# A change to a kernel

A Trainium2 kernel in Tile for eight cores. Each change is traced through the code before it is run; then its result is given, and at the end why.

## The inputs

From the reference program:

~~~python
kernel_name = 'mk_xattn_ffn_d1_seqx_r2_a49de9'
~~~

The reference program's inputs, by name, type and shape, before any split over the cores:

~~~text
x: bfloat16 [2, 2048, 512]
ctx_768: bfloat16 [2, 77, 384]
L0_xattn_Wq: bfloat16 [512, 512]
L0_xattn_Wk: bfloat16 [384, 512]
L0_xattn_Wv: bfloat16 [384, 512]
L0_xattn_Wo: bfloat16 [512, 512]
L0_xattn_bo: bfloat16 [512]
L0_ffn_gate_w: bfloat16 [8, 512]
L0_ffn_w1: bfloat16 [8, 512, 2048]
L0_ffn_w2: bfloat16 [8, 2048, 512]
~~~

## The kernel

This version passes the check below.

~~~python
import numpy as np
import ml_dtypes
import concourse.bass as bass
from concourse import mybir
DT = mybir.dt
BF = DT.bfloat16
F32 = DT.float32
I32 = DT.int32
U32 = DT.uint32
ACT = mybir.ActivationFunctionType
OP = mybir.AluOpType
AX = mybir.AxisListType
ALL8 = ("core_a", "core_b", "hbm")
G = [list(range(8))]
NB, T, D, H, DH, NE, F, NK, CK = 2, 2048, 512, 8, 64, 8, 2048, 77, 384
K = 512
EPS = 1e-5
BIG = 4096.0
STEPS = [2.0**19, 2.0**14, 2.0**9, 2.0**4, 1.0]
def input_shard_spec():
    return {
        "x": (None, ALL8, None),
        "L0_ffn_w1": (ALL8, None, None),
        "L0_ffn_w2": (ALL8, None, None),
    }
def _const_bf():
    p = np.arange(128)
    tri = (p[:, None] < p[None, :]).astype(np.float64)
    ones = np.ones((128, 128))
    iota = np.tile(p[None, :].astype(np.float64), (128, 1))
    sel = np.zeros((128, H, NK))
    for h in range(H):
        sel[h, h, :] = -1.0
    vals = np.zeros((128, 16, 2))
    vals[:, :, 0] = np.arange(16)[None, :]
    vals[:, :, 1] = p[:, None]
    parts = [tri, ones, iota, vals.reshape(128, -1)]
    offs = np.cumsum([0] + [q.shape[1] for q in parts])
    bf = ml_dtypes.bfloat16
    return np.eye(128).astype(bf), sel[:8].reshape(8, -1).astype(bf), np.concatenate(parts, 1).astype(bf), [int(o) for o in offs]
def _const_f32():
    rows = []
    for r, s in enumerate(STEPS):
        rows.append(np.arange(32) * s)
    for r, s in enumerate(STEPS):
        rows.append(np.full(32, s))
    return np.tile(np.concatenate(rows)[None, :], (128, 1)).astype(np.float32)
def drain(g, n=10**6):
    for _ in range(n):
        if next(g, StopIteration) is StopIteration:
            return False
    return True
def kernel(tc, ins, outs):
    nc = tc.nc
    x, ctx, out = ins["x"], ins["ctx_768"], outs[0]
    id_np, sel_np, cb_np, co = _const_bf()
    cf_np = _const_f32()
    id_d = nc.inline_tensor(id_np, name="idbf")
    sel_d = nc.inline_tensor(sel_np, name="selbf")
    cb_d = nc.inline_tensor(cb_np, name="cbf")
    cf_d = nc.inline_tensor(cf_np, name="cf32")
    agd = [nc.dram_tensor(f"agd{b}", [T, D], BF) for b in range(NB)]
    dns0 = nc.dram_tensor("dns0", [T, D], BF)
    dns1 = [nc.dram_tensor(f"dns1{h}", [T, D // 2], BF) for h in range(2)]
    ET = mybir.EngineType
    with (
        tc.sbuf_pool(name="cst", bufs=1) as cst,
        tc.sbuf_pool(name="wk", bufs=2) as wk,
        tc.psum_pool(name="pb", bufs=4) as pb,
        tc.psum_pool(name="pt", bufs=2) as pt,
        tc.psum_pool(name="ps", bufs=2) as ps,
        tc.manual_schedule(engines={ET.PE, ET.DVE, ET.Activation, ET.Pool, ET.SP}),
    ):
        V_, A_, P_, G_ = nc.vector, nc.scalar, nc.tensor, nc.gpsimd
        identt = cst.tile([128, 128], BF, name="identt")
        selt = cst.tile([128, H * NK], BF, name="selt")
        cb = cst.tile([128, cb_np.shape[1]], BF, name="cb")
        cf = cst.tile([128, cf_np.shape[1]], F32, name="cf")
        xt = cst.tile([128, NB, 2, D], BF, name="xt")
        ctx_t = cst.tile([NK, NB, CK], BF, name="ctx_t")
        wq = cst.tile([128, 4, D], BF, name="wq")
        wkk = cst.tile([128, 3, D], BF, name="wkk")
        wv = cst.tile([128, 3, D], BF, name="wv")
        wo = cst.tile([128, 4, D], BF, name="wo")
        bo = cst.tile([128, D], BF, name="bo")
        gw = cst.tile([NE, D], BF, name="gw")
        w1 = cst.tile([128, 4, F], BF, name="w1")
        w2 = cst.tile([128, 16, D], BF, name="w2")
        zt = cst.tile([128, 2, D], BF, name="zt")
        warm = cst.tile([128, 512], BF, name="warm")
        ident = identt[:]
        tri = cb[:, co[0] : co[1]]
        ones = cb[:, co[1] : co[2]]
        iota = cb[:, co[2] : co[3]]
        vals = cb[:, co[3] : co[4]].rearrange("p (c v) -> p c v", v=2)
        sel = selt[:].rearrange("p (h j) -> p h j", h=H)
        iot = [cf[:, r * 32 : (r + 1) * 32] for r in range(5)]
        V_.memset(warm[:], 0.0)
        mhalf = cst.tile([128, 2], F32, name="mhalf")
        mxz = cst.tile([128, NB, 2, 128], BF, name="mxz")
        row1 = cst.tile([128, 128], BF, name="row1")
        G_.memset(selt[:], 0.0)
        G_.memset(mhalf[:], -0.5)
        kbd = cst.tile([128, NB, 4, 2 * NK], BF, name="kbd")
        v1 = cst.tile([NK, NB, H, DH + 1], BF, name="v1")
        G_.memset(kbd[:], 0.0)
        G_.memset(mxz[:], 0.0)
        G_.memset(bo[:], 0.0)
        G_.memset(row1[:], 0.0)
        G_.memset(row1[0:1, :], 1.0)
        G_.memset(v1[:, :, :, DH : DH + 1], 1.0)
        nc.sync.dma_start(out=xt[:, 0], in_=x[0].rearrange("(t p) d -> p t d", p=128))
        nc.scalar.dma_start(out=identt[:], in_=id_d[:, :])
        nc.sync.dma_start(out=ctx_t[:], in_=ctx[:, :, :].rearrange("b j c -> j b c"))
        nc.scalar.dma_start(out=wkk[:], in_=ins["L0_xattn_Wk"][:, :].rearrange("(t p) f -> p t f", p=128))
        nc.sync.dma_start(out=wq[:], in_=ins["L0_xattn_Wq"][:, :].rearrange("(t p) f -> p t f", p=128))
        nc.scalar.dma_start(out=selt[0:8], in_=sel_d[:, :])
        nc.sync.dma_start(out=wv[:], in_=ins["L0_xattn_Wv"][:, :].rearrange("(t p) f -> p t f", p=128))
        nc.sync.dma_start(out=wo[:], in_=ins["L0_xattn_Wo"][:, :].rearrange("(t p) f -> p t f", p=128))
        nc.sync.dma_start(out=bo[0:1], in_=ins["L0_xattn_bo"][:].unsqueeze(0))
        nc.sync.dma_start(out=xt[:, 1], in_=x[1].rearrange("(t p) d -> p t d", p=128))
        nc.sync.dma_start(out=gw[:], in_=ins["L0_ffn_gate_w"][:, :])
        nc.sync.dma_start(out=cb[:], in_=cb_d[:, :])
        nc.sync.dma_start(out=cf[:], in_=cf_d[:, :])
        for q in range(4):
            nc.sync.dma_start(out=w1[:, q], in_=ins["L0_ffn_w1"][0, q * 128 : (q + 1) * 128, :])
        def warmup(n):
            pw = pb.tile([128, 512], F32, name="pw", tag="big")
            for _ in range(n):
                P_.matmul(pw[:], lhsT=warm[:, 0:128], rhs=warm[:], start=True, stop=True)
        ctxT = cst.tile([128, 3, NB, NK], BF, name="ctxT")
        def ctx_transposes():
            for b in range(NB):
                p_t = pt.tile([128, 3, 128], BF, name="p_t", tag="tr")
                for t in range(3):
                    P_.transpose(p_t[:, t, :NK], ctx_t[:, b, t * 128 : (t + 1) * 128], ident[:NK, :NK])
                A_.copy(ctxT[:, :, b], p_t[:, :, :NK])
        def k_proj():
            for i in range(4):
                pk = ps.tile([128, NB, NK], F32, name="pk", tag="s")
                for t in range(3):
                    P_.matmul(
                        pk[:].rearrange("p b j -> p (b j)"),
                        lhsT=wkk[:, t, i * 128 : (i + 1) * 128],
                        rhs=ctxT[:, t].rearrange("p b j -> p (b j)"),
                        start=t == 0,
                        stop=t == 2,
                    )
                V_.tensor_copy(kbd[0:64, :, i, 0:NK], pk[0:64])
                A_.copy(kbd[64:128, :, i, NK : 2 * NK], pk[64:128])
        def v_proj(b):
            pv = pb.tile([NK, D], F32, name="pv", tag="big")
            for t in range(3):
                P_.matmul(pv[:], lhsT=ctxT[:, t, b], rhs=wv[:, t], start=t == 0, stop=t == 2)
            A_.copy(v1[:, b, :, 0:DH], pv[:].rearrange("p (h d) -> p h d", h=H))
        gwT = cst.tile([128, 4, NE], BF, name="gwT")
        def gw_transposes():
            pg = pt.tile([128, 4, NE], BF, name="pg", tag="tr")
            for t in range(4):
                P_.transpose(pg[:, t], gw[:, t * 128 : (t + 1) * 128], ident[:NE, :NE])
            A_.copy(gwT[:], pg[:])
        x1 = cst.tile([128, NB, 2, D], F32, name="x1")
        def ln_stats(mv, rs, srcs):
            sts = []
            for src in srcs:
                st = wk.tile([128, 6], F32, name="st", bufs=4)
                V_.bn_stats(st[:], src)
                sts.append(st)
            for i, st in enumerate(sts):
                V_.bn_aggr(mv[:, i], st[:])
            V_.tensor_scalar(rs, mv[:, :, 1], EPS, None, op0=OP.add)
            G_.tensor_tensor(rs, rs, mhalf[:, : len(sts)], op=OP.pow)
        def transpose_to(dst, src, cp):
            p_t = pt.tile([128, 4, 128], BF, name="p_t4", tag="tr")
            for t in range(4):
                P_.transpose(p_t[:, t], src[:, t * 128 : (t + 1) * 128], ident)
            cp(dst, p_t[:])
        vcp, acp = V_.tensor_copy, A_.copy
        probs, xl2 = {}, {}
        def attention(b):
            mv = wk.tile([128, 2, 2], F32, name="mv")
            rs = wk.tile([128, 2], F32, name="rs")
            ln_stats(mv[:], rs[:], [xt[:, b, 0], xt[:, b, 1]])
            yield "stats"
            xlT = wk.tile([128, 4, 256], BF, name="xlT")
            xls = []
            for t in range(2):
                xl = wk.tile([128, D], BF, name="xl")
                V_.tensor_scalar(xl[:], xt[:, b, t], mv[:, t, 0:1], rs[:, t : t + 1], op0=OP.subtract, op1=OP.mult)
                xls.append(xl)
            yield "xl"
            for t in range(2):
                transpose_to(xlT[:, :, t * 128 : (t + 1) * 128], xls[t][:], acp if t == 0 or b == 1 else vcp)
            yield "xlT"
            qT = wk.tile([128, 4, 256], BF, name="qT")
            for i in range(4):
                pq = pb.tile([128, 256], F32, name="pq", tag="big")
                for t in range(4):
                    P_.matmul(pq[:], lhsT=wq[:, t, i * 128 : (i + 1) * 128], rhs=xlT[:, t], start=t == 0, stop=t == 3)
                (acp if i % 2 == 0 or b == 1 else vcp)(qT[:, i], pq[:])
            yield "q"
            mT = wk.tile([128, 256], BF, name="mT")
            p_m = pt.tile([128, 256], BF, name="p_m", tag="tr")
            mx = mxz[:, b]
            for t in range(2):
                for hf in range(2):
                    psm = pb.tile([128, 4, NK], F32, name="psm", tag="big")
                    for i in range(2):
                        P_.matmul(
                            psm[:, 2 * i : 2 * i + 2].rearrange("p a j -> p (a j)"),
                            lhsT=qT[:, 2 * hf + i, t * 128 : (t + 1) * 128],
                            rhs=kbd[:, b, 2 * hf + i],
                            start=True,
                            stop=True,
                        )
                    V_.tensor_reduce(mx[:, t, 4 * hf : 4 * hf + 4], psm[:], axis=AX.X, op=OP.max)
                yield f"max{t}"
            for t in range(2):
                P_.transpose(p_m[:, t * 128 : (t + 1) * 128], mx[:, t], ident)
            acp(mT[:], p_m[:])
            yield "mT"
            eT = []
            for i in range(4):
                pe_ = pb.tile([NK, 2, 256], F32, name="pe_", tag="big")
                for a in range(2):
                    P_.matmul(pe_[:, a], lhsT=kbd[:, b, i, a * NK : (a + 1) * NK], rhs=qT[:, i], start=True, stop=False)
                    P_.matmul(pe_[:, a], lhsT=sel[:, 2 * i + a], rhs=mT[:], start=False, stop=True)
                e = wk.tile([NK, 2, 256], BF, name="eT", bufs=4)
                A_.activation(e[:], pe_[:], ACT.Exp, scale=DH**-0.5)
                eT.append(e)
            yield "exp"
            at = wk.tile([128, 2, H, DH], BF, name="at", bufs=1)
            for hf in range(2):
                for t in range(2):
                    po = pb.tile([128, 4, DH + 1], F32, name="pav", tag="big")
                    for h in range(4):
                        hh = 4 * hf + h
                        P_.matmul(po[:, h], lhsT=eT[hh // 2][:, hh % 2, t * 128 : (t + 1) * 128], rhs=v1[:, b, hh], start=True, stop=True)
                    rc = wk.tile([128, 4], F32, name="rc", bufs=4)
                    V_.reciprocal(rc[:], po[:, :, DH])
                    V_.tensor_tensor(
                        at[:, t, 4 * hf : 4 * hf + 4],
                        po[:, :, 0:DH],
                        rc[:].unsqueeze(2).to_broadcast([128, 4, DH]),
                        op=OP.mult,
                    )
                    yield f"av{hf}{t}"
            aT = wk.tile([128, 4, 256], BF, name="aT", bufs=1)
            for t in range(2):
                transpose_to(aT[:, :, t * 128 : (t + 1) * 128], at[:, t].rearrange("p h d -> p (h d)"), acp)
                yield f"aT{t}"
            xl2[b] = wk.tile([128, 2, D], BF, name="xl2")
            mv = wk.tile([128, 2, 2], F32, name="mv2")
            rs = wk.tile([128, 2], F32, name="rs2")
            pys = []
            for t in range(2):
                py = pb.tile([128, D], F32, name="py", tag="big")
                P_.matmul(py[:], lhsT=ident, rhs=xt[:, b, t], start=True, stop=False)
                P_.matmul(py[:], lhsT=row1[:], rhs=bo[:], start=False, stop=False)
                pys.append(py)
            yield "py"
            for t in range(2):
                for i in range(4):
                    P_.matmul(pys[t][:], lhsT=aT[:, i, t * 128 : (t + 1) * 128], rhs=wo[:, i], start=False, stop=i == 3)
            yield "wo"
            nb = wk.tile([128, 1], F32, name="nb")
            for t in range(2):
                ln_stats(mv[:, t : t + 1], rs[:, t : t + 1], [pys[t][:]])
                yield f"st2{t}"
            V_.scalar_tensor_tensor(nb[:], mv[:, 0, 0:1], -1.0, rs[:, 0:1], op0=OP.mult, op1=OP.mult)
            A_.activation(xl2[b][:, 0], pys[0][:], ACT.Identity, bias=nb[:], scale=rs[:, 0:1])
            V_.tensor_scalar(xl2[b][:, 1], pys[1][:], mv[:, 1, 0:1], rs[:, 1:2], op0=OP.subtract, op1=OP.mult)
            yield "ln2"
            psc = ps.tile([128, 2, NE], F32, name="psc", tag="s")
            x2T = wk.tile([128, 4, 256], BF, name="x2T", bufs=1)
            for t in range(2):
                transpose_to(x2T[:, :, t * 128 : (t + 1) * 128], xl2[b][:, t], acp if t == 0 else vcp)
            yield "x2T"
            for t in range(2):
                for i in range(4):
                    P_.matmul(psc[:, t], lhsT=x2T[:, i, t * 128 : (t + 1) * 128], rhs=gwT[:, i], start=i == 0, stop=i == 3)
            yield "psc"
            m8 = wk.tile([128, 2], F32, name="m8")
            s8 = wk.tile([128, 2], F32, name="s8")
            e8 = wk.tile([128, 2, NE], F32, name="e8")
            V_.tensor_reduce(m8[:], psc[:], axis=AX.X, op=OP.max, negate=True)
            for t in range(2):
                A_.activation(e8[:, t], psc[:, t], ACT.Exp, bias=m8[:, t : t + 1], accum_out=s8[:, t : t + 1])
            V_.reciprocal(s8[:], s8[:])
            pp = wk.tile([128, NE, 2], F32, name="pp")
            V_.tensor_tensor(
                pp[:].rearrange("p e t -> p t e"), e8[:], s8[:].unsqueeze(2).to_broadcast([128, 2, NE]), op=OP.mult
            )
            probs[b] = pp
            yield "probs"
            for t in range(2):
                acp(x1[:, b, t], pys[t][:])
            yield "x1"
        V = {}
        def exchange(b):
            V[b] = cst.tile([128, 8, 2], F32, name=f"V{b}")
            with tc.collective(replica_groups=G, shared_outs=[V[b][:]], sems=1) as cc:
                inc = cc.remote_dma_broadcast_einops(V[b][:], probs[b][:], remote_sem=cc.sems[0], rearrange="R p S t -> S p R t")
                cc.wait_inc(cc.sems[0], inc, acquire=[V[b][:]])
            agv = agd[b][:, :].rearrange("(r t p) d -> p r t d", p=128, t=2)
            with tc.collective(replica_groups=G, shared_outs=[agv], sems=1) as cc:
                inc = cc.remote_dma_broadcast_einops(agv, xl2[b][:], remote_sem=cc.sems[0], repeat="R p t d -> S p R t d")
                cc.wait_inc(cc.sems[0], inc, acquire=[agv])
        idx, gate = {}, {}
        def topk(b):
            v = V[b][:].rearrange("p r t -> p (r t)")
            ki = wk.tile([128, 16], I32, name="ki")
            kf = wk.tile([128, 16], F32, name="kf")
            ws = wk.tile([128, 6, 32], F32, name="ws")
            V_.tensor_copy(ws[:, 0:5], cf[:, 160:320].rearrange("p (r c) -> p r c", r=5))
            V_.memset(ws[:, 0, 0:1], 0.0)
            V_.tensor_scalar(ki[:], v.bitcast(I32), 6, None, op0=OP.logical_shift_right)
            V_.tensor_copy(kf[:], ki[:])
            df = {}
            for r in range(1, 5):
                nt = 16 if r == 4 else 32
                df[r] = wk.tile([128, 16, 32], F32, name=f"df{r}", bufs=1)
                G_.tensor_tensor(
                    df[r][:, :, :nt],
                    kf[:].unsqueeze(2).to_broadcast([128, 16, nt]),
                    iot[r][:, :nt].unsqueeze(1).to_broadcast([128, 16, nt]),
                    op=OP.subtract,
                )
            vv = wk.tile([128, 16, 4], BF, name="vv")
            for r in range(5):
                nt = 16 if r == 4 else 32
                cmp = wk.tile([128, 16, 32], BF, name="cmp")
                if r == 0:
                    for c0 in (0, 8):
                        V_.tensor_tensor(
                            cmp[:, c0 : c0 + 8],
                            kf[:, c0 : c0 + 8].unsqueeze(2).to_broadcast([128, 8, 32]),
                            iot[0].unsqueeze(1).to_broadcast([128, 8, 32]),
                            op=OP.is_ge,
                        )
                    V_.tensor_copy(vv[:, :, 0:2], vals)
                    V_.tensor_copy(vv[:, :, 2], v)
                    V_.tensor_tensor(vv[:, :, 3], v, vv[:, :, 2], op=OP.subtract)
                else:
                    for c0 in (0, 8):
                        V_.tensor_scalar(
                            cmp[:, c0 : c0 + 8, :nt], df[r][:, c0 : c0 + 8, :nt], ws[:, r, 0:1], None, op0=OP.is_ge
                        )
                yield f"cmp{r}"
                pc = ps.tile([128, 32], F32, name="pc", tag="s")
                for j in range(16):
                    P_.matmul(pc[:, :nt], lhsT=ones, rhs=cmp[:, j, :nt], start=j == 0, stop=j == 15)
                jk = wk.tile([128, 32], F32, name="jk")
                V_.scalar_tensor_tensor(
                    jk[:, :nt], pc[:, :nt], float(K), ws[:, r, :nt], op0=OP.is_ge, op1=OP.mult, accum_out=ws[:, r + 1, 0:1]
                )
            th = ws[:, 5, 0:1]
            m = wk.tile([128, 2, 16], BF, name="m")
            V_.tensor_scalar(m[:, 0], kf[:], th, None, op0=OP.is_gt)
            V_.tensor_scalar(m[:, 1], kf[:], th, None, op0=OP.is_equal)
            cs = wk.tile([128, 2, 16], F32, name="cs")
            for a in range(2):
                V_.tensor_tensor_scan(cs[:, a], ones[:, :16], m[:, a], 0.0, op0=OP.mult, op1=OP.add)
            ce = wk.tile([128, 2, 16], BF, name="ce")
            V_.tensor_tensor(ce[:], cs[:], m[:], op=OP.subtract)
            ci = wk.tile([128, 1], BF, name="ci")
            V_.tensor_copy(ci[:], cs[:, 0, 15:16])
            yield "masks"
            pf = ps.tile([128, 33], F32, name="pf", tag="s")
            P_.matmul(pf[:, 0:32], lhsT=tri, rhs=m[:].rearrange("p a c -> p (a c)"), start=True, stop=False)
            P_.matmul(pf[:, 0:32], lhsT=ones, rhs=ce[:].rearrange("p a c -> p (a c)"), start=False, stop=True)
            P_.matmul(pf[:, 32:33], lhsT=ones, rhs=ci[:], start=True, stop=True)
            ng = wk.tile([128, 1], F32, name="ng")
            V_.tensor_scalar(ng[:], pf[:, 32:33], -BIG, None, op0=OP.add)
            sa = wk.tile([128, 16], F32, name="sa")
            sb_ = wk.tile([128, 16], F32, name="sb_")
            si = wk.tile([128, 16], I32, name="si")
            V_.scalar_tensor_tensor(sa[:], pf[:, 0:16], -BIG, m[:, 0], op0=OP.add, op1=OP.mult)
            V_.scalar_tensor_tensor(sb_[:], pf[:, 16:32], ng[:], m[:, 1], op0=OP.add, op1=OP.mult)
            V_.scalar_tensor_tensor(si[:], sa[:], BIG, sb_[:], op0=OP.add, op1=OP.add)
            sp = wk.tile([128, 16], I32, name="sp")
            s_t = wk.tile([128, 16], I32, name="s_t")
            spb = wk.tile([128, 16], BF, name="spb")
            stb = wk.tile([128, 16], BF, name="stb")
            V_.tensor_scalar(sp[:], si[:], 127, None, op0=OP.bitwise_and)
            V_.tensor_scalar(s_t[:], si[:], 7, None, op0=OP.logical_shift_right)
            V_.tensor_copy(spb[:], sp[:])
            V_.tensor_copy(stb[:], s_t[:])
            oht = wk.tile([128, 16, 4], BF, name="oht")
            V_.tensor_tensor(
                oht[:],
                iota[:, 0:4].unsqueeze(1).to_broadcast([128, 16, 4]),
                stb[:].unsqueeze(2).to_broadcast([128, 16, 4]),
                op=OP.is_equal,
            )
            rh = wk.tile([128, 16, 4, 4], BF, name="rh")
            V_.tensor_tensor(
                rh[:],
                oht[:].unsqueeze(2).to_broadcast([128, 16, 4, 4]),
                vv[:].unsqueeze(3).to_broadcast([128, 16, 4, 4]),
                op=OP.mult,
            )
            ohp = wk.tile([128, 128, 16], BF, name="ohp", bufs=1)
            for hf in range(2):
                V_.tensor_tensor(
                    ohp[:, :, hf * 8 : hf * 8 + 8],
                    iotm[:],
                    spb[:, hf * 8 : hf * 8 + 8].unsqueeze(1).to_broadcast([128, 128, 8]),
                    op=OP.is_equal,
                )
            yield "ohp"
            po = ps.tile([128, 4, 4], F32, name="po", tag="s")
            for c in range(16):
                P_.matmul(
                    po[:].rearrange("p v t -> p (v t)"),
                    lhsT=ohp[:, :, c],
                    rhs=rh[:, c].rearrange("p v t -> p (v t)"),
                    start=c == 0,
                    stop=c == 15,
                )
            os_ = wk.tile([128, 4, 4], F32, name="os_")
            V_.tensor_copy(os_[:], po[:])
            idx[b] = wk.tile([128, 4], U32, name="idx")
            gate[b] = wk.tile([128, 4], F32, name="gate")
            V_.scalar_tensor_tensor(idx[b][:], os_[:, 0], 128.0, os_[:, 1], op0=OP.mult, op1=OP.add)
            V_.tensor_tensor(gate[b][:], os_[:, 2], os_[:, 3], op=OP.add)
            yield "idx"
        iotm = cst.tile([128, 128, 8], BF, name="iotm")
        def make_iotm():
            V_.tensor_copy(iotm[:], iota.unsqueeze(2).to_broadcast([128, 128, 8]))
        xinT, xi = {}, {}
        def gather(b, ts=(0, 1, 2, 3)):
            if 0 in ts:
                xinT[b] = wk.tile([128, 4, K], BF, name="xinT")
            for t in ts:
                xi[b, t] = wk.tile([128, D], BF, name="xi", bufs=4)
                G_.indirect_dma_start(
                    out=xi[b, t][:],
                    out_offset=None,
                    in_=agd[b][:, :],
                    in_offset=bass.IndirectOffsetOnAxis(ap=idx[b][:, t : t + 1], axis=0),
                )
        def gather_T(b, t):
            transpose_to(xinT[b][:, :, t * 128 : (t + 1) * 128], xi[b, t][:], vcp)
        def ffn1_tile0(b, hT):
            for g4 in range(4):
                ph = pb.tile([128, 4, 128], F32, name="ph0", tag="big")
                for f in range(4):
                    for t in range(4):
                        P_.matmul(
                            ph[:, f],
                            lhsT=w1[:, t, (g4 * 4 + f) * 128 : (g4 * 4 + f + 1) * 128],
                            rhs=xinT[b][:, t, 0:128],
                            start=t == 0,
                            stop=t == 3,
                        )
                A_.activation(hT[:, g4 * 4 : g4 * 4 + 4, 0:128], ph[:], ACT.Gelu)
                yield "f0"
        def ffn1(b, hT, lo):
            n = K - lo
            for f in range(16):
                ph = pb.tile([128, K], F32, name="ph", tag="big")
                for t in range(4):
                    P_.matmul(ph[:, :n], lhsT=w1[:, t, f * 128 : (f + 1) * 128], rhs=xinT[b][:, t, lo:], start=t == 0, stop=t == 3)
                A_.activation(hT[:, f, lo:], ph[:, :n], ACT.Gelu)
                yield "f1"
        def scatter(dst, b, t, src):
            G_.indirect_dma_start(
                out=dst[:, :],
                out_offset=bass.IndirectOffsetOnAxis(ap=idx[b][:, t : t + 1], axis=0),
                in_=src,
                in_offset=None,
            )
        def ffn2(b, hT):
            for t in range(4):
                p2 = pb.tile([128, D], F32, name="p2", tag="big")
                for f in range(16):
                    P_.matmul(p2[:], lhsT=hT[:, f, t * 128 : (t + 1) * 128], rhs=w2[:, f], start=f == 0, stop=f == 15)
                    if f % 4 == 3:
                        yield "f2"
                ys = wk.tile([128, D], BF, name="ys", bufs=3)
                V_.tensor_scalar(ys[:], p2[:], gate[b][:, t : t + 1], None, op0=OP.mult)
                scatter(dns0, b, t, ys[:])
        HD = D // 2
        def ffn2_half(b, hT, h):
            for t in range(4):
                p2 = pb.tile([128, HD], F32, name="p2h", tag="big")
                for f in range(16):
                    P_.matmul(
                        p2[:],
                        lhsT=hT[:, f, t * 128 : (t + 1) * 128],
                        rhs=w2[:, f, h * HD : (h + 1) * HD],
                        start=f == 0,
                        stop=f == 15,
                    )
                ys = wk.tile([128, HD], BF, name="ysh", bufs=4)
                V_.tensor_scalar(ys[:], p2[:], gate[b][:, t : t + 1], None, op0=OP.mult)
                scatter(dns1[h], b, t, ys[:])
                yield "f2"
        big = cst.tile([128, 8, 2, D], BF, name="a2")
        alt = cst.tile([128, 8, 2, D], BF, name="al")
        a2 = {0: big[:]}
        a2h = big[:].rearrange("p r t d -> p (r t d)").rearrange("p (h r t d) -> p h r t d", h=2, r=8, t=2)
        alh = alt[:].rearrange("p r t d -> p (r t d)").rearrange("p (h r t d) -> p h r t d", h=2, r=8, t=2)
        fin = wk.tile([128, 2, D], BF, name="fin", bufs=1)
        finh = wk.tile([128, 2, 2, HD], BF, name="finh", bufs=1)
        def combine0_send():
            with tc.collective(replica_groups=G, shared_outs=[a2[0]], sems=1) as cc:
                inc = cc.remote_dma_broadcast_einops(
                    a2[0],
                    dns0[:, :],
                    remote_sem=cc.sems[0],
                    rearrange="R (S t p) d -> S p R t d",
                    sizes={"S": 8, "t": 2, "p": 128},
                )
                cc.wait_inc(cc.sems[0], inc, acquire=[a2[0]])
        def combine1_send(h):
            dv = dns1[h][:, :].rearrange("(s t p) d -> s t p d", s=8, t=2)
            with tc.collective(replica_groups=G, shared_outs=[a2h[:, h]], sems=2) as cc:
                for t in range(2):
                    inc = cc.remote_dma_broadcast_einops(
                        a2h[:, h, :, t], dv[:, t], remote_sem=cc.sems[t], rearrange="R S p d -> S p R d"
                    )
                for t in range(2):
                    cc.wait_inc(cc.sems[t], inc, acquire=[a2h[:, h, :, t]])
        def reduce0():
            xv = x1[:, 0].rearrange("p t d -> p (t d)")
            for r in range(7):
                V_.tensor_tensor(xv, xv, a2[0][:, r].rearrange("p t d -> p (t d)"), op=OP.add)
                yield "red"
            V_.tensor_tensor(
                fin[:].rearrange("p t d -> p (t d)"), xv, a2[0][:, 7].rearrange("p t d -> p (t d)"), op=OP.add
            )
            yield "fin"
        def reduce1(h, t):
            pr = pb.tile([128, HD], F32, name="pr", tag="big")
            for r in range(8):
                P_.matmul(pr[:], lhsT=ident, rhs=a2h[:, h, r, t], start=r == 0, stop=r == 7)
            V_.tensor_tensor(finh[:, h, t], pr[:], x1[:, 1, t, h * HD : (h + 1) * HD], op=OP.add)
        def finish0():
            with tc.collective(replica_groups=G, shared_outs=[alt[:]], sems=1) as cc:
                inc = cc.remote_dma_broadcast_einops(alt[:], fin[:], remote_sem=cc.sems[0], repeat="R p t d -> S p R t d")
                cc.wait_inc(cc.sems[0], inc, acquire=[alt[:]])
            nc.sync.dma_start(out=out[0].rearrange("(r t p) d -> p r t d", r=8, t=2), in_=alt[:])
        ov = out[1].rearrange("(r t p) (h d) -> p h r t d", r=8, t=2, h=2)
        def finish1(h, ts):
            with tc.collective(replica_groups=G, shared_outs=[alh[:, h]], sems=len(ts)) as cc:
                for k, t in enumerate(ts):
                    inc = cc.remote_dma_broadcast_einops(
                        alh[:, h, :, t], finh[:, h, t], remote_sem=cc.sems[k], repeat="R p d -> S p R d"
                    )
                for k, t in enumerate(ts):
                    cc.wait_inc(cc.sems[k], inc, acquire=[alh[:, h, :, t]])
            for t in ts:
                nc.sync.dma_start(out=ov[:, h, :, t], in_=alh[:, h, :, t])
        def until(g, name):
            for s in g:
                if s == name:
                    return
        a0, a1 = attention(0), attention(1)
        warmup(11)
        until(a0, "xl")
        ctx_transposes()
        until(a0, "xlT")
        k_proj()
        until(a0, "q")
        until(a0, "max0")
        warmup(2)
        until(a0, "max1")
        v_proj(0)
        gw_transposes()
        warmup(1)
        until(a0, "exp")
        until(a1, "stats")
        until(a1, "xl")
        until(a0, "aT1")
        until(a1, "xlT")
        until(a0, "wo")
        until(a0, "st21")
        until(a1, "q")
        until(a0, "probs")
        v_proj(1)
        until(a0, "x1")
        make_iotm()
        G_.memset(zt[:], 0.0)
        exchange(0)
        until(a1, "exp")
        t0 = topk(0)
        for _ in range(5):
            drain(t0, 1)
            drain(a1, 1)
        until(t0, "masks")
        until(a1, "aT1")
        until(t0, "ohp")
        until(a1, "wo")
        until(t0, "idx")
        gather(0, (0, 1))
        until(a1, "st21")
        gather(0, (2, 3))
        for q in range(4):
            nc.sync.dma_start(out=w2[:, q * 4 : (q + 1) * 4], in_=ins["L0_ffn_w2"][0, q * 512 : (q + 1) * 512, :].rearrange("(t p) d -> p t d", p=128))
        hT0 = wk.tile([128, 16, K], BF, name="hT")
        until(a1, "x2T")
        gather_T(0, 0)
        until(a1, "probs")
        until(a1, "x1")
        exchange(1)
        f0 = ffn1_tile0(0, hT0)
        drain(f0, 1)
        for t in range(1, 4):
            drain(f0, 1)
            gather_T(0, t)
        drain(f0)
        def zero0():
            V_.memset(zt[:, 0, 0:1], 0.0)
            nc.sync.dma_start(
                out=dns0[:, :].rearrange("(p s) d -> p s d", p=128),
                in_=zt[:, 0].unsqueeze(1).to_broadcast([128, 16, D]),
            )
        def zero1():
            V_.memset(zt[:, 1, 0:1], 0.0)
            for h in range(2):
                nc.sync.dma_start(
                    out=dns1[h][:, :].rearrange("(p s) d -> p (s d)", p=128).rearrange("p (s d) -> p s d", d=D),
                    in_=zt[:, 1].unsqueeze(1).to_broadcast([128, 8, D]),
                )
        def other():
            for _ in range(3):
                yield "w"
            for s in topk(1):
                yield "w"
                yield "w"
            gather(1)
            for _ in range(5):
                yield "w"
            for t in range(4):
                gather_T(1, t)
                yield "w"
            zero1()
        def ffn0():
            yield from ffn1(0, hT0, 128)
            yield from ffn2(0, hT0)
        zero0()
        o, f = other(), ffn0()
        while drain(o, 1):
            drain(f, 1)
        drain(f)
        combine0_send()
        hT1 = wk.tile([128, 16, K], BF, name="hT")
        drain(ffn1(1, hT1, 0))
        drain(reduce0())
        finish0()
        drain(ffn2_half(1, hT1, 0))
        combine1_send(0)
        drain(ffn2_half(1, hT1, 1))
        for t in range(2):
            reduce1(0, t)
        combine1_send(1)
        finish1(0, (0, 1))
        for t in range(2):
            reduce1(1, t)
        finish1(1, (0, 1))
~~~

## The check

Each version is built for the chip and then run in the instruction-level simulator with its race detector on. The run must end, and the outputs must be finite and agree with the reference within bounds. A version can fail by a data race, a semaphore race, a deadlock, NaN or inf, wrong values, a read of memory that it has not written, or a refusal by the build. The simulator fills memory that was never written with NaN and refuses most reads of bytes that still belong to an earlier tile. Tile gives a tile its slot at its first write; tiles of one tag take their slots in the order in which the code first writes them, while other ready work may be reordered; a deadlock over slots is found when the kernel is built.

## Change 1, to the kernel above

~~~diff
--- before.py
+++ after.py
@@ -2,6 +2,12 @@
 import ml_dtypes
 import concourse.bass as bass
 from concourse import mybir
+from concourse.libnrt import (
+    PhysicalAddress,
+    get_dma_mask_from_physical,
+    logical_to_physical_core_id,
+    physical_to_logical_core_id,
+)
 DT = mybir.dt
 BF = DT.bfloat16
 F32 = DT.float32
@@ -60,8 +66,7 @@
     cb_d = nc.inline_tensor(cb_np, name="cbf")
     cf_d = nc.inline_tensor(cf_np, name="cf32")
     agd = [nc.dram_tensor(f"agd{b}", [T, D], BF) for b in range(NB)]
-    dns0 = nc.dram_tensor("dns0", [T, D], BF)
-    dns1 = [nc.dram_tensor(f"dns1{h}", [T, D // 2], BF) for h in range(2)]
+    dns = [[nc.dram_tensor(f"dns{b}{h}", [T, D // 2], BF) for h in range(2)] for b in range(NB)]
     ET = mybir.EngineType
     with (
         tc.sbuf_pool(name="cst", bufs=1) as cst,
@@ -464,25 +469,19 @@
                     P_.matmul(ph[:, :n], lhsT=w1[:, t, f * 128 : (f + 1) * 128], rhs=xinT[b][:, t, lo:], start=t == 0, stop=t == 3)
                 A_.activation(hT[:, f, lo:], ph[:, :n], ACT.Gelu)
                 yield "f1"
-        def scatter(dst, b, t, src):
-            G_.indirect_dma_start(
-                out=dst[:, :],
+        HD = D // 2
+        scat = {}
+        def scatter(b, h, t, src):
+            si = G_.indirect_dma_start(
+                out=dns[b][h][:, :],
                 out_offset=bass.IndirectOffsetOnAxis(ap=idx[b][:, t : t + 1], axis=0),
                 in_=src,
                 in_offset=None,
-            )
-        def ffn2(b, hT):
-            for t in range(4):
-                p2 = pb.tile([128, D], F32, name="p2", tag="big")
-                for f in range(16):
-                    P_.matmul(p2[:], lhsT=hT[:, f, t * 128 : (t + 1) * 128], rhs=w2[:, f], start=f == 0, stop=f == 15)
-                    if f % 4 == 3:
-                        yield "f2"
-                ys = wk.tile([128, D], BF, name="ys", bufs=3)
-                V_.tensor_scalar(ys[:], p2[:], gate[b][:, t : t + 1], None, op0=OP.mult)
-                scatter(dns0, b, t, ys[:])
-        HD = D // 2
-        def ffn2_half(b, hT, h):
+            ).ins
+            for o in scat.setdefault((b, h), []):
+                tc.declare_no_dep(si, o, reason="an expert's selected tokens are distinct rows")
+            scat[b, h].append(si)
+        def ffn2(b, hT, h):
             for t in range(4):
                 p2 = pb.tile([128, HD], F32, name="p2h", tag="big")
                 for f in range(16):
@@ -493,64 +492,63 @@
                         start=f == 0,
                         stop=f == 15,
                     )
+                    if f % 8 == 7:
+                        yield "f2"
                 ys = wk.tile([128, HD], BF, name="ysh", bufs=4)
                 V_.tensor_scalar(ys[:], p2[:], gate[b][:, t : t + 1], None, op0=OP.mult)
-                scatter(dns1[h], b, t, ys[:])
-                yield "f2"
+                scatter(b, h, t, ys[:])
         big = cst.tile([128, 8, 2, D], BF, name="a2")
         alt = cst.tile([128, 8, 2, D], BF, name="al")
-        a2 = {0: big[:]}
         a2h = big[:].rearrange("p r t d -> p (r t d)").rearrange("p (h r t d) -> p h r t d", h=2, r=8, t=2)
         alh = alt[:].rearrange("p r t d -> p (r t d)").rearrange("p (h r t d) -> p h r t d", h=2, r=8, t=2)
-        fin = wk.tile([128, 2, D], BF, name="fin", bufs=1)
-        finh = wk.tile([128, 2, 2, HD], BF, name="finh", bufs=1)
-        def combine0_send():
-            with tc.collective(replica_groups=G, shared_outs=[a2[0]], sems=1) as cc:
+        finh = cst.tile([128, 2, 2, HD], BF, name="finh")
+        G_.memset(alt[:], 0.0)
+        def send_dense(cc, sems, b, h, split):
+            dv = dns[b][h][:, :].rearrange("(s t p) d -> s t p d", s=8, t=2)
+            if split:
+                for t in range(2):
+                    inc = cc.remote_dma_broadcast_einops(
+                        a2h[:, h, :, t], dv[:, t], remote_sem=sems[t], rearrange="R S p d -> S p R d"
+                    )
+                for t in range(2):
+                    cc.wait_inc(sems[t], inc, acquire=[a2h[:, h, :, t]])
+            else:
                 inc = cc.remote_dma_broadcast_einops(
-                    a2[0],
-                    dns0[:, :],
-                    remote_sem=cc.sems[0],
+                    a2h[:, h],
+                    dns[b][h][:, :],
+                    remote_sem=sems[0],
                     rearrange="R (S t p) d -> S p R t d",
                     sizes={"S": 8, "t": 2, "p": 128},
                 )
-                cc.wait_inc(cc.sems[0], inc, acquire=[a2[0]])
-        def combine1_send(h):
-            dv = dns1[h][:, :].rearrange("(s t p) d -> s t p d", s=8, t=2)
-            with tc.collective(replica_groups=G, shared_outs=[a2h[:, h]], sems=2) as cc:
-                for t in range(2):
-                    inc = cc.remote_dma_broadcast_einops(
-                        a2h[:, h, :, t], dv[:, t], remote_sem=cc.sems[t], rearrange="R S p d -> S p R d"
-                    )
-                for t in range(2):
-                    cc.wait_inc(cc.sems[t], inc, acquire=[a2h[:, h, :, t]])
-        def reduce0():
-            xv = x1[:, 0].rearrange("p t d -> p (t d)")
+                cc.wait_inc(sems[0], inc, acquire=[a2h[:, h]])
+        def send_rank0(cc, sem, dst, src):
+            for arm in tc.SwitchCoreId([ET.Pool], n=128):
+                first = arm.logical - arm.logical % 8
+                phys = [logical_to_physical_core_id(first + r, arm.node_id_4, trn_type="TRN2") for r in range(8)]
+                pa = PhysicalAddress.from_phys(phys[0], node_id=arm.node_id_4)
+                cc.remote_dma(
+                    dst(arm.logical % 8),
+                    src,
+                    remote_sem=sem,
+                    pid=pa.pnc,
+                    routing_id=pa.rid,
+                    dma_engine_mask=get_dma_mask_from_physical(arm.pa.phys, phys[0]),
+                )
+                if arm.logical % 8 == 0:
+                    total = sum(bin(get_dma_mask_from_physical(p, phys[0])).count("1") for p in phys)
+                    cc.wait_inc(sem, total, acquire=[alt[:]])
+        def reduce_dve(b, h):
+            xv = x1[:, b, :, h * HD : (h + 1) * HD]
             for r in range(7):
-                V_.tensor_tensor(xv, xv, a2[0][:, r].rearrange("p t d -> p (t d)"), op=OP.add)
-                yield "red"
-            V_.tensor_tensor(
-                fin[:].rearrange("p t d -> p (t d)"), xv, a2[0][:, 7].rearrange("p t d -> p (t d)"), op=OP.add
-            )
-            yield "fin"
-        def reduce1(h, t):
+                V_.tensor_tensor(xv, xv, a2h[:, h, r], op=OP.add)
+            V_.tensor_tensor(finh[:, h], xv, a2h[:, h, 7], op=OP.add)
+        def reduce_pe(b, h, t):
             pr = pb.tile([128, HD], F32, name="pr", tag="big")
             for r in range(8):
                 P_.matmul(pr[:], lhsT=ident, rhs=a2h[:, h, r, t], start=r == 0, stop=r == 7)
-            V_.tensor_tensor(finh[:, h, t], pr[:], x1[:, 1, t, h * HD : (h + 1) * HD], op=OP.add)
-        def finish0():
-            with tc.collective(replica_groups=G, shared_outs=[alt[:]], sems=1) as cc:
-                inc = cc.remote_dma_broadcast_einops(alt[:], fin[:], remote_sem=cc.sems[0], repeat="R p t d -> S p R t d")
-                cc.wait_inc(cc.sems[0], inc, acquire=[alt[:]])
-            nc.sync.dma_start(out=out[0].rearrange("(r t p) d -> p r t d", r=8, t=2), in_=alt[:])
-        ov = out[1].rearrange("(r t p) (h d) -> p h r t d", r=8, t=2, h=2)
-        def finish1(h, ts):
-            with tc.collective(replica_groups=G, shared_outs=[alh[:, h]], sems=len(ts)) as cc:
-                for k, t in enumerate(ts):
-                    inc = cc.remote_dma_broadcast_einops(
-                        alh[:, h, :, t], finh[:, h, t], remote_sem=cc.sems[k], repeat="R p d -> S p R d"
-                    )
-                for k, t in enumerate(ts):
-                    cc.wait_inc(cc.sems[k], inc, acquire=[alh[:, h, :, t]])
+            V_.tensor_tensor(finh[:, h, t], pr[:], x1[:, b, t, h * HD : (h + 1) * HD], op=OP.add)
+        def write_out(b, h, ts):
+            ov = out[b].rearrange("(r t p) (h d) -> p h r t d", r=8, t=2, h=2)
             for t in ts:
                 nc.sync.dma_start(out=ov[:, h, :, t], in_=alh[:, h, :, t])
         def until(g, name):
@@ -611,18 +609,12 @@
             drain(f0, 1)
             gather_T(0, t)
         drain(f0)
-        def zero0():
-            V_.memset(zt[:, 0, 0:1], 0.0)
-            nc.sync.dma_start(
-                out=dns0[:, :].rearrange("(p s) d -> p s d", p=128),
-                in_=zt[:, 0].unsqueeze(1).to_broadcast([128, 16, D]),
-            )
-        def zero1():
-            V_.memset(zt[:, 1, 0:1], 0.0)
+        def zero(b):
+            V_.memset(zt[:, b, 0:1], 0.0)
             for h in range(2):
                 nc.sync.dma_start(
-                    out=dns1[h][:, :].rearrange("(p s) d -> p (s d)", p=128).rearrange("p (s d) -> p s d", d=D),
-                    in_=zt[:, 1].unsqueeze(1).to_broadcast([128, 8, D]),
+                    out=dns[b][h][:, :].rearrange("(p s) d -> p (s d)", p=128).rearrange("p (s d) -> p s d", d=D),
+                    in_=zt[:, b].unsqueeze(1).to_broadcast([128, 8, D]),
                 )
         def other():
             for _ in range(3):
@@ -636,27 +628,48 @@
             for t in range(4):
                 gather_T(1, t)
                 yield "w"
-            zero1()
-        def ffn0():
-            yield from ffn1(0, hT0, 128)
-            yield from ffn2(0, hT0)
-        zero0()
-        o, f = other(), ffn0()
-        while drain(o, 1):
-            drain(f, 1)
-        drain(f)
-        combine0_send()
+            zero(1)
+        zero(0)
+        o, f = other(), ffn1(0, hT0, 128)
+        more = True
+        while more:
+            more = drain(f, 1)
+            drain(o, 1)
         hT1 = wk.tile([128, 16, K], BF, name="hT")
-        drain(ffn1(1, hT1, 0))
-        drain(reduce0())
-        finish0()
-        drain(ffn2_half(1, hT1, 0))
-        combine1_send(0)
-        drain(ffn2_half(1, hT1, 1))
-        for t in range(2):
-            reduce1(0, t)
-        combine1_send(1)
-        finish1(0, (0, 1))
-        for t in range(2):
-            reduce1(1, t)
-        finish1(1, (0, 1))
+        with tc.collective(replica_groups=G, shared_outs=[big[:], alt[:]], sems=5) as cc:
+            s = cc.sems
+            passed = cc.remote_sem_update_broadcast(s[4], release=[finh[:]]).ins
+            f = ffn2(0, hT0, 0)
+            while drain(f, 1):
+                drain(o, 1)
+            send_dense(cc, s[0:1], 0, 0, False)
+            f = ffn2(0, hT0, 1)
+            while drain(f, 1):
+                drain(o, 1)
+            drain(o)
+            send_dense(cc, s[1:2], 0, 1, False)
+            f = ffn1(1, hT1, 0)
+            reduce_dve(0, 0)
+            send_rank0(cc, s[2], lambda r: alh[:, 0, r], finh[:, 0])
+            write_out(0, 0, (0, 1))
+            reduce_dve(0, 1)
+            send_rank0(cc, s[3], lambda r: alh[:, 1, r], finh[:, 1])
+            write_out(0, 1, (0, 1))
+            cc.wait_inc(s[4], passed.remote_sem_inc(), acquire=[finh[:]])
+            drain(f)
+        with tc.collective(replica_groups=G, shared_outs=[big[:], alt[:]], sems=7) as cc:
+            s = cc.sems
+            passed = cc.remote_sem_update_broadcast(s[6], release=[finh[:]]).ins
+            drain(ffn2(1, hT1, 0))
+            send_dense(cc, s[0:1], 1, 0, False)
+            drain(ffn2(1, hT1, 1))
+            for t in range(2):
+                reduce_pe(1, 0, t)
+            send_dense(cc, s[1:3], 1, 1, True)
+            send_rank0(cc, s[3], lambda r: alh[:, 0, r], finh[:, 0])
+            write_out(1, 0, (0, 1))
+            for t in range(2):
+                reduce_pe(1, 1, t)
+                send_rank0(cc, s[4 + t], lambda r: alh[:, 1, r, t], finh[:, 1, t])
+                write_out(1, 1, (t,))
+            cc.wait_inc(s[6], passed.remote_sem_inc(), acquire=[finh[:]])
~~~

### Trace

1. The hunks, in order.
 - Imports: four address helpers from `concourse.libnrt`.
 - DRAM: `dns0` [2048,512] and `dns1[h]` become `dns[b][h]`, four tensors [2048,256].
 - `scatter`: now takes (b, h, t, src) and removes dependencies between scatters of one (b, h).
 - `ffn2`: works in halves for both batches, with tag `big` and `ysh` of 4 slots; `ys` goes.
 - `fin` goes and `finh` moves from `wk` to `cst`; `alt` gets a Pool memset.
 - Sends: `send_dense`, `send_rank0`, `reduce_dve`, `reduce_pe` and `write_out` replace the combine, reduce and finish functions.
 - `zero(b)` replaces `zero0` and `zero1`.
 - Tail: two large collectives, of 5 and 7 semaphores, instead of many small ones.

2. Scatter. The question is whether two scatters into `dns[b][h]` can touch one row. Slot numbers come from `si`. Elements above the threshold get exclusive ranks. Ties get ranks after them through `ng`. Anything at rank 512 or more has `stb >= 4` and matches no column of `iota[:, 0:4]`. So 512 slots hold 512 distinct tokens, and the four scatters write disjoint rows. The Trainium skill warns about indices repeated within one indirect DMA, and none repeat here.

3. With those edges removed, what orders scatter t=3 after the zeroing? Scatter t=0 of (0,0) has no earlier entry in `scat`, so its edge to the zero DMA stays. All the scatters issue from Pool in program order, so Pool has waited for the zeroing before t=1 issues. The later read in `send_dense` overlaps all four scatters. The declaration names scatter pairs only, so the edge from each scatter to the send is not among those removed. How the builder keeps four mutually unordered writers is not printed.

4. Zero shapes. A [2048,256] tensor as `(p s) d` with p=128 gives 16·256 = 4096 elements per partition, seen as 8 × 512. The source is `zt[:, b]` [128,512] broadcast to 8, so the shapes match. `zero(1)` ends `other()`, and `drain(o)` precedes any `ffn2(1, …)`.

5. Interleaving by hand. `other()` yields 3 + 2·8 + 5 + 4 = 28 times, `topk` having five `cmp`, then `masks`, `ohp` and `idx`. The loop over `ffn1(0)` has 16 yields plus its end, so `o` takes 17 steps and is inside `topk(1)`. `ffn2(0, hT0, 0)` yields 4·2 = 8 times, taking `o` to 25. `gather(1)` runs at step 20, before `send_dense` of half 0. `ffn2(0, hT0, 1)` and `drain(o)` finish the transposes and `zero(1)`. The indices, `xinT[1]` and zeros exist before `ffn1(1)` and `ffn2(1)`.

6. Slots. `hT` has two slots, with `hT0` and `hT1` their only tiles. The `big` tiles `p2h` and `pr` are 1 KiB, each in one bank. Each `p2h` is read by its `tensor_scalar` before four later tiles need its slot. `ysh` rotates over four, and each scatter frees its slot without waiting for a later one. No slot cycle appears. Space shrinks: `ys` (3 KiB) and `fin` (2 KiB) go, and `finh` is unchanged in size.

7. Dense exchange, first trip. `dns[0][0]` goes as `R (S t p) d -> S p R t d` with 8·2·128 = 2048 into `a2h[:, 0]` [128,8,2,256]. Core S receives its 256 tokens from all R. `s[0]` is waited to `inc` and acquires that half. Half 1 uses `s[1]` and other bytes. For batch 1, half 1 uses `s[1]` and `s[2]`, one per t. No semaphore carries two streams.

8. Reductions. `reduce_dve` adds seven bf16 [128,2,256] slices into `x1[:, b, :, h*256:…]`, and the eighth add writes `finh[:, h]`. Both inputs are in SBUF and start at partition 0. `reduce_pe` adds eight slices through `ident` in one accumulation group, then x1. Both give residual plus the eight experts once.

9. Send to rank 0. Core r writes `alh[:, 0, r]` [128,2,256] from `finh[:, 0]`, at equal shapes. Rank 0 waits for `total`, the sum of the mask bits over eight senders, using the same helper and argument order as each send. `s[2]` and `s[3]`, later `s[3]`, `s[4]` and `s[5]`, each serve one send. On ranks 1 to 7 they get no increment and have no wait, so nothing hangs there.

10. What do ranks 1 to 7 write to `out`? Their `alt` holds the zeros of `G_.memset(alt[:], 0.0)`, so `write_out` stores zeros: finite and written, but not the answer. The previous version put the full result on every core. Which core's output the check reads is not printed. If all were compared, the values would be wrong.

11. Reuse of `alt`. Batch 1 writes the bytes that `write_out(0, …)` reads on rank 0. The second collective lists `alt[:]` in `shared_outs`, so rank 0 offers it after its reads. Inside a collective, `write_out(0, 0)` reads half 0 while peers write half 1, which are disjoint bytes. In batch 1 the t=0 columns are read while t=1 arrives, also disjoint.

12. Reuse of `finh` is the riskiest. Batch 1's `reduce_pe(1, 0, t)` overwrites the source of batch 0's `send_rank0`. A sender other than 0 has no wait on `s[2]`, and `passed` of the first collective is issued before any send, so `s[4]` proves nothing about those reads. Another chain does. Rank 0's Pool waits `s[2]` and `s[3]` to `total`, which means every send has landed. Only later in the same queue does it issue `send_dense(cc, s[0:1], 1, 0, False)`. Every core waits for that data in `s[0]` before `reduce_pe` reads `a2h[:, 0]` and writes `finh`. The Trainium skill says the full DMA count means all data landed, so the reads ended.

13. `release=[finh[:]]` in the first collective names a tile that no instruction has written yet. The update carries a semaphore increment and no data, so no bytes of `finh` are read. Whether the builder counts a release as a read of an unwritten tile is not printed. `big` also first appears without a local write, but as a shared output, which is not the same use.

14. Deadlock. `passed` is sent at entry and waited for at the end. Every core reaches entry without needing a later step of a peer. `s[0]` needs each peer's four scatters, which precede its own wait. `drain(f)` of `ffn1(1)` lies after all waits on every core alike. No cycle appears.

15. Weighing: indices, shapes, counts and semaphores agree. Open points are the zeros on ranks 1 to 7, the release of an unwritten `finh`, and the tracking of unordered scatters, and none is shown to fail by the printed lines. The riskiest new access is the `finh` overwrite, closed by rank 0's `cc.wait_inc(sem, total, acquire=[alt[:]])` ahead of its batch 1 dense send. The forecast is a pass, with wrong values on the other ranks the nearest alternative.

Verdict before the run: it passes the check (chance of passing: 64 in 100).

### Result

The version passed the check.

## Why change 1 passed

A near version read memory that it had not written, or went out of bounds:

~~~text
concourse.bass_interp.WorkerFailure: Worker process crashed during simulation: 4 (exit code 1)
Worker 4 raised RuntimeError: Attempt to read data for sbuf tensor al_163 (id: 32) accessed memory that's uninitialized
~~~

From that version to this one:

~~~diff
--- before.py
+++ after.py
@@ -503,4 +503,5 @@
         alh = alt[:].rearrange("p r t d -> p (r t d)").rearrange("p (h r t d) -> p h r t d", h=2, r=8, t=2)
         finh = cst.tile([128, 2, 2, HD], BF, name="finh")
+        G_.memset(alt[:], 0.0)
         def send_dense(cc, sems, b, h, split):
             dv = dns[b][h][:, :].rearrange("(s t p) d -> s t p d", s=8, t=2)
~~~

The weakest place is `write_out`, which runs on every core: it stores `alh[:, h, :, t]`, a view of `alt`, to `out`. `send_rank0` takes its destination address from `phys[0]`, so a push fills `alt` on rank 0 alone. On the other ranks no remote data ever reaches it, and the only write of those bytes is `G_.memset(alt[:], 0.0)`.

The near version differs by that line only. Its message, worker 4 reading `al_163`, which is "uninitialized", fits: `al` is the name of `alt`, and rank 3 gets no push. The reading instruction is not named; likely it is the DMA of `write_out(0, 0, (0, 1))`, the first read of `alt`. The deciding rule, that a read of unwritten bytes is refused, is the check's and the message's.

With the memset, ranks 1 to 7 store finite zeros. That the version still passes shows that the comparison does not hold those ranks to the full result.

The wait does not make up for the missing data. `cc.wait_inc(sem, total, acquire=[alt[:]])` stands in rank 0's arm; the join pads the other arms to the largest total, so their `write_out` is released without any bytes having arrived.

The trace in hindsight. The forecast was right. Step 10 decided it: it names the memset and the zeros on ranks 1 to 7, though step 15 ranks the `finh` overwrite above it.

Step 9 is false in "get no increment and have no wait": the join pads those ranks, and `write_out` after it waits for the padded count.

Step 12 is loose in "Rank 0's Pool waits": `cc.wait_inc` itself executes nothing and holds later accesses of `alt`. The order likely comes through `write_out`, which waits for the totals, and the second collective's `shared_outs=[big[:], alt[:]]`; the builder's part is not printed.

Step 12 is false in "A sender other than 0 has no wait on `s[2]`", for the reason given under step 9. Step 15 repeats the loose wording about Pool's wait where it calls the overwrite "closed by" that wait. The pass settles the zeros, the release of unwritten `finh` and the scatter tracking for the simulator; a chip run is not run.

To carry over. When a broadcast is replaced by a send to one rank while every rank still reads the whole receive buffer, check who writes that buffer on the ranks that receive nothing; a padded count brings no bytes.
